# A change to a kernel

A Trainium2 kernel in Tile for eight cores. Each change is traced through the code before it is run; then its result is given, and at the end why.

## The reference

~~~python
import numpy as np
import jax
import jax.numpy as jnp
def _softmax(x, axis=-1):
    return jax.nn.softmax(x, axis=axis)
def _gelu(x):
    return jax.nn.gelu(x, approximate=True)
def _silu(x):
    return jax.nn.silu(x)
def _sigmoid(x):
    return jax.nn.sigmoid(x)
def _layernorm(x, axis=-1, eps=1e-05):
    m = jnp.mean(x, axis=axis, keepdims=True)
    v = jnp.var(x, axis=axis, keepdims=True)
    return (x - m) / jnp.sqrt(v + eps)
def _scatter_add(tgt, idx, src, axis=0):
    return tgt.at[idx].add(src)
def _segment_sum(src, seg, n):
    return jax.ops.segment_sum(src, seg, n)
kernel_name = 'mk_adj_resnorm_d1_adj_r2_9131c3'
def setup_float32(seed: int=0):
    np.random.seed(seed)
    _w = jnp.asarray
    def _rec_inputs():
        import jax
        import jax.numpy as jnp
        _gk = jax.random.key(0)
        x = -0.0005963 + 1.001 * jax.random.normal(jax.random.fold_in(_gk, 1), (2048, 256), jnp.float32)
        _a = jax.random.bernoulli(jax.random.fold_in(_gk, 2), 0.00390625, (2048, 2048))
        _af = _a.astype(jnp.float32)
        adj = _af
        return (x, adj)
    x, adj = _rec_inputs()
    def _L0_gnn_setup():
        import jax, jax.numpy as jnp
        import numpy as np
        N = 3072
        D_IN = 256
        D_OUT = 256
        DENSITY = 0.005
        key = jax.random.key(0)
        ks = jax.random.split(key, 12)
        x = jax.random.normal(ks[0], (N, D_IN), dtype=jnp.float32)
        adj_a = (jax.random.uniform(ks[1], (N, N)) < DENSITY).astype(jnp.float32)
        adj_b = (jax.random.uniform(ks[2], (N, N)) < DENSITY).astype(jnp.float32)
        W_sa = jax.random.normal(ks[3], (D_IN, D_OUT), dtype=jnp.float32) * (1.414 / np.sqrt(D_IN + D_OUT))
        a_sa = jax.random.normal(ks[4], (1, 2 * D_OUT), dtype=jnp.float32) * (1.414 / np.sqrt(1 + 2 * D_OUT))
        stdv = 1.0 / np.sqrt(D_OUT)
        W_gcnb = jax.random.uniform(ks[5], (D_IN, D_OUT), minval=-stdv, maxval=stdv, dtype=jnp.float32)
        b_gcnb = jax.random.uniform(ks[6], (D_OUT,), minval=-stdv, maxval=stdv, dtype=jnp.float32)
        s = 1.0 / np.sqrt(2 * D_IN)
        Wa = jax.random.uniform(ks[7], (1, 2 * D_IN), minval=-s, maxval=s, dtype=jnp.float32)
        ba = jax.random.uniform(ks[8], (1,), minval=-s, maxval=s, dtype=jnp.float32)
        Wb = jax.random.uniform(ks[9], (1, 2 * D_IN), minval=-s, maxval=s, dtype=jnp.float32)
        bb = jax.random.uniform(ks[10], (1,), minval=-s, maxval=s, dtype=jnp.float32)
        return {'x': x, 'adj_a': adj_a, 'adj_b': adj_b, 'W_sa': W_sa, 'a_sa': a_sa, 'W_gcnb': W_gcnb, 'b_gcnb': b_gcnb, 'Wa': Wa, 'ba': ba, 'Wb': Wb, 'bb': bb}
    _L0_gnn_all = _L0_gnn_setup()
    _L0_gnn_in = {k: v for k, v in _L0_gnn_all.items() if k in ('W_sa', 'a_sa', 'W_gcnb', 'b_gcnb', 'Wa', 'ba', 'Wb', 'bb')}
    del _L0_gnn_all
    return {'x': x, 'adj': adj, 'L0_gnn_W_sa': _L0_gnn_in['W_sa'], 'L0_gnn_a_sa': _L0_gnn_in['a_sa'], 'L0_gnn_W_gcnb': _L0_gnn_in['W_gcnb'], 'L0_gnn_b_gcnb': _L0_gnn_in['b_gcnb'], 'L0_gnn_Wa': _L0_gnn_in['Wa'], 'L0_gnn_ba': _L0_gnn_in['ba'], 'L0_gnn_Wb': _L0_gnn_in['Wb'], 'L0_gnn_bb': _L0_gnn_in['bb']}
def reference_float32(x, adj, L0_gnn_W_sa, L0_gnn_a_sa, L0_gnn_W_gcnb, L0_gnn_b_gcnb, L0_gnn_Wa, L0_gnn_ba, L0_gnn_Wb, L0_gnn_bb):
    import jax
    import jax.numpy as jnp
    def _L0_gnn_ref(x, adj_a, adj_b, W_sa, a_sa, W_gcnb, b_gcnb, Wa, ba, Wb, bb):
        import jax, jax.numpy as jnp
        import numpy as np
        N = 3072
        D_IN = 256
        D_OUT = 256
        DENSITY = 0.005
        type_sum_a = adj_a @ x
        type_sum_b = adj_b @ x
        attn_a = jax.nn.sigmoid(jnp.concatenate([type_sum_a, x], axis=1) @ Wa.T + ba)
        attn_b = jax.nn.sigmoid(jnp.concatenate([type_sum_b, x], axis=1) @ Wb.T + bb)
        h = x @ W_sa
        Hd = h.shape[1]
        s_left = h @ a_sa[0, :Hd]
        s_right = h @ a_sa[0, Hd:]
        scores = s_left[:, None] + s_right[None, :]
        e = jnp.where(adj_a != 0, jnp.exp(-jax.nn.leaky_relu(scores, 0.01)), 0.0)
        attn = e / (jnp.sum(e, axis=1, keepdims=True) + 1e-05)
        x_a = attn @ h
        x_b = adj_b @ (x @ W_gcnb) + b_gcnb
        return jax.nn.sigmoid(attn_a * x_a + attn_b * x_b)
    x = _layernorm(x + _L0_gnn_ref(x, adj, adj, L0_gnn_W_sa, L0_gnn_a_sa, L0_gnn_W_gcnb, L0_gnn_b_gcnb, L0_gnn_Wa, L0_gnn_ba, L0_gnn_Wb, L0_gnn_bb), axis=-1)
    return x
_drawn_inputs = setup_float32
def setup_float32(seed=0):
    import zlib
    import numpy as np
    out = dict(_drawn_inputs(seed))
    spreads = {}
    factors = {'L0_gnn_a_sa': 2.762, 'L0_gnn_b_gcnb': 8.0, 'L0_gnn_Wa': 2.769}
    for name, (base, spread) in spreads.items():
        noise = np.random.default_rng([zlib.crc32(name.encode()), seed]).standard_normal(out[name].shape)
        drawn = base * np.exp(spread * noise) if base else spread * noise
        out[name] = jnp.asarray(drawn.astype(out[name].dtype))
    for name, factor in factors.items():
        out[name] = (out[name] * factor).astype(out[name].dtype)
    return out
def setup_inputs():
    return {k: jnp.asarray(v).astype(jnp.bfloat16) for k, v in setup_float32(0).items()}
def reference(**inputs):
    out = reference_float32(**{k: v.astype(jnp.float32) for k, v in inputs.items()})
    return jax.tree.map(lambda v: v.astype(jnp.bfloat16), out)
~~~

## The kernel

This version passes the check below.

~~~python
import concourse.bass as bass
import concourse.tile as tile
from concourse import mybir
from concourse.masks import make_identity
F32 = mybir.dt.float32
BF = mybir.dt.bfloat16
ALU = mybir.AluOpType
ACTF = mybir.ActivationFunctionType
ENG = mybir.EngineType
GROUPS = [list(range(8))]
XS = 272
def input_shard_spec():
    return {
        "adj": (("core_a", "core_b", "hbm"), None),
        "x": (("core_a", "core_b", "hbm"), None),
    }
def kernel(tc, ins, outs):
    nc = tc.nc
    x, adj = ins["x"], ins["adj"]
    W, a = ins["L0_gnn_W_sa"], ins["L0_gnn_a_sa"]
    Wg, bg = ins["L0_gnn_W_gcnb"], ins["L0_gnn_b_gcnb"]
    Wa, ba, Wb, bb = ins["L0_gnn_Wa"], ins["L0_gnn_ba"], ins["L0_gnn_Wb"], ins["L0_gnn_bb"]
    out = outs[0]
    with (
        tc.sbuf_pool(name="const", bufs=1) as cp,
        tc.sbuf_pool(name="work", bufs=2) as wp,
        tc.psum_pool(name="ps_tr", bufs=2) as ptr,
        tc.psum_pool(name="ps_acc", bufs=1) as pacc,
        tc.manual_schedule(engines={ENG.PE, ENG.SP}),
    ):
        xo = cp.tile([128, 2, 256], BF, name="xo")
        W_sb = cp.tile([128, 2, 256], BF, name="W_sb")
        adj_sb = [cp.tile([128, 2048], BF, name=f"adj{t}") for t in range(2)]
        Wg_sb = cp.tile([128, 2, 256], BF, name="Wg_sb")
        a_row = cp.tile([1, 512], BF, name="a_row")
        wrow = cp.tile([8, 128], BF, name="wrow")
        brow = cp.tile([1, 258], BF, name="brow")
        adj_v = adj.rearrange("(p t) j -> t p j", t=2)
        nc.sync.dma_start(out=xo[:], in_=x.rearrange("(p t) d -> p t d", t=2))
        nc.sync.dma_start(out=W_sb[:], in_=W.rearrange("(k p) o -> p k o", p=128))
        nc.sync.dma_start(out=adj_sb[0][:], in_=adj_v[0])
        nc.scalar.dma_start(out=a_row[:], in_=a[:, :])
        for l, w in enumerate((Wa, Wb)):
            nc.scalar.dma_start(out=wrow[4 * l : 4 * l + 4, :], in_=w.rearrange("o (h f) -> (o h) f", h=4))
        nc.scalar.dma_start(out=brow[:, 0:256], in_=bg.rearrange("(o f) -> o f", o=1))
        nc.scalar.dma_start(out=brow[:, 256:257], in_=ba.rearrange("(o f) -> o f", o=1))
        nc.scalar.dma_start(out=brow[:, 257:258], in_=bb.rearrange("(o f) -> o f", o=1))
        ident = cp.tile([128, 128], BF, name="ident")
        make_identity(nc, ident[:])
        identf = cp.tile([24, 24], F32, name="identf")
        nc.vector.tensor_copy(out=identf[:], in_=ident[0:24, 0:24])
        ones = cp.tile([1, 128], BF, name="ones")
        nc.vector.memset(ones[:], 1.0)
        mhalf = cp.tile([128, 1], F32, name="mhalf")
        nc.vector.memset(mhalf[:], -0.5)
        lneps = cp.tile([128, 1], F32, name="lneps")
        nc.vector.memset(lneps[:], 1e-5)
        xe = cp.tile([128, 8, 2, XS], BF, name="xe")
        rows_all = cp.tile([24, 256], F32, name="rows_all")
        y_all = [cp.tile([128, 8, 256], BF, name=f"y_all{t}") for t in range(2)]
        with tc.collective(
            replica_groups=GROUPS,
            shared_outs=[xe[:], rows_all[:], y_all[0][:], y_all[1][:]],
            sems=5,
        ) as cc:
            for t in range(2):
                inc = cc.remote_dma_broadcast_einops(
                    xe[:, :, t, 0:256], xo[:, t, :], remote_sem=cc.sems[t], repeat="R p d -> S p R d")
                cc.wait_inc(cc.sems[t], inc, acquire=[xe[:, :, t, 0:256]])
            nc.sync.dma_start(out=adj_sb[1][:], in_=adj_v[1])
            nc.sync.dma_start(out=Wg_sb[:], in_=Wg.rearrange("(k p) o -> p k o", p=128))
            z_ps = pacc.tile([128, 512], F32, name="z_ps")
            nc.tensor.matmul(z_ps[:], lhsT=ones[:], rhs=a_row[:], start=True, stop=True)
            w32 = cp.tile([128, 2, 2], F32, name="w32")
            junk = cp.tile([128, 256], F32, name="junk")
            for l in (1, 0):
                for k in range(2):
                    nc.vector.scalar_tensor_tensor(
                        out=junk[:], in0=W_sb[:, k, :], scalar=1.0, in1=z_ps[:, l * 256 : (l + 1) * 256],
                        op0=ALU.mult, op1=ALU.mult, accum_out=w32[:, k, l : l + 1],
                    )
            mps = pacc.tile([128, 512], F32, name="mps")
            wT = pacc.tile([128, 2, 2, 2], BF, name="tps")
            nc.tensor.transpose(wT[:].rearrange("p l h k -> p (l h k)"), wrow[:], ident[0:8, 0:8])
            cols = cp.tile([128, 2, 2, 3], BF, name="cols")
            nc.vector.tensor_copy(out=cols[:, 1, :, 1:3], in_=wT[:, :, 0, :].rearrange("p l k -> p k l"))
            nc.vector.tensor_copy(out=cols[:, 0, :, 0:2], in_=wT[:, :, 1, :].rearrange("p l k -> p k l"))
            nc.vector.tensor_copy(out=cols[:, 1, :, 0:1], in_=w32[:, :, 1:2])
            nc.vector.tensor_copy(out=cols[:, 0, :, 2:3], in_=w32[:, :, 0:1])
            wlB = cp.tile([128, 2, 128], BF, name="wlB")
            nc.vector.tensor_copy(out=wlB[:], in_=w32[:, :, 0:1].to_broadcast([128, 2, 128]))
            xoT_ps = ptr.tile([128, 2, 2, 128], BF, name="aT_ps")
            xoT = cp.tile([128, 2, 2, 128], BF, name="xoT")
            for k in range(2):
                for t in range(2):
                    nc.tensor.transpose(xoT_ps[:, k, t, :], xo[:, t, k * 128 : (k + 1) * 128], ident[:])
            nc.scalar.copy(out=xoT[:], in_=xoT_ps[:])
            for k in range(2):
                nc.tensor.matmul(mps[0:3, 0:256], lhsT=cols[:, 1, k, :], rhs=xoT[:, k].rearrange("p t i -> p (t i)"),
                                 start=(k == 0), stop=(k == 1))
            rows = cp.tile([3, 256], F32, name="rows")
            nc.vector.tensor_copy(out=rows[:], in_=mps[0:3, 0:256])
            inc = cc.remote_dma_broadcast_einops(
                rows_all[:], rows[:], remote_sem=cc.sems[2], repeat="R a f -> S (R a) f")
            cc.wait_inc(cc.sems[2], inc, acquire=[rows_all[:]])
            slB = pacc.tile([128, 2, 128], F32, name="slB")
            for k in range(2):
                nc.tensor.matmul(slB[:].rearrange("p t i -> p (t i)"), lhsT=wlB[:, k],
                                 rhs=xoT[:, k].rearrange("p t i -> p (t i)"), start=(k == 0), stop=(k == 1))
            for t in range(2):
                for k in range(2):
                    nc.tensor.matmul(mps[:, 320 + t : 321 + t], lhsT=xoT[:, k, t, :], rhs=cols[:, 0, k, 2:3],
                                     start=(t == 0 and k == 0), stop=(k == 1), skip_group_check=True)
            el = cp.tile([128, 2], F32, name="el")
            nc.scalar.activation(out=el[:], in_=mps[:, 320:322], func=ACTF.Exp, scale=0.01)
            eps = cp.tile([128, 2], F32, name="eps")
            nc.vector.tensor_scalar(out=eps[:], in0=el[:], scalar1=1e-5, scalar2=None, op0=ALU.mult)
            aT, eT, E1 = {}, {}, {}
            xq = cp.tile([128, 8, 2, XS], BF, name="xq")
            nb = cp.tile([128, 2, 8], F32, name="nb")
            q = cp.tile([128, 2, 8], F32, name="q")
            def transposes(t, g):
                ps = ptr.tile([128, 4, 2, 128], BF, name="aT_ps")
                aT[t, g] = cp.tile([128, 4, 2, 128], BF, name=f"aT{t}{g}")
                for r4 in range(4):
                    r = g * 4 + r4
                    for b in range(2):
                        nc.tensor.transpose(
                            ps[:, r4, b, :],
                            adj_sb[t][:, r * 256 : (r + 1) * 256].rearrange("p (q b) -> p b q", b=2)[:, b, :],
                            ident[:])
                nc.scalar.copy(out=aT[t, g][:], in_=ps[:])
            def weights(t, g):
                E1[t, g] = cp.tile([128, 4, 2, 128], BF, name=f"E{t}{g}")
                eT[t, g] = cp.tile([128, 4, 2, 128], BF, name=f"eT{t}{g}")
                for r4 in range(4):
                    for b in range(2):
                        nc.scalar.activation(out=E1[t, g][:, r4, b, :], in_=slB[:, t, :], func=ACTF.Exp,
                                             scale=-0.99, bias=nb[:, b, g * 4 + r4 : g * 4 + r4 + 1])
                nc.vector.scalar_tensor_tensor(out=eT[t, g][:], in0=aT[t, g][:], scalar=0.0, in1=E1[t, g][:],
                                               op0=ALU.not_equal, op1=ALU.min)
            def scale_x(g):
                for r in range(4 * g, 4 * g + 4):
                    for b in range(2):
                        nc.vector.tensor_scalar(out=xq[:, r, b, 0:256], in0=xe[:, r, b, 0:256],
                                                scalar1=q[:, b, r : r + 1], scalar2=None, op0=ALU.mult)
            ts_ps = {}
            u_ps = {}
            def type_sum(t, g):
                if g == 0:
                    ts_ps[t] = pacc.tile([128, 258], F32, name="ts_ps")
                ps = ts_ps[t]
                for b in range(2):
                    for r4 in range(4):
                        nc.tensor.matmul(ps[:], lhsT=aT[t, g][:, r4, b, :], rhs=xe[:, g * 4 + r4, b, 0:258],
                                         start=(g == 0 and r4 == 0 and b == 0), stop=False, skip_group_check=True)
                if g == 1:
                    for k in range(2):
                        nc.tensor.matmul(ps[:, 256:258], lhsT=xoT[:, k, t, :], rhs=cols[:, 0, k, 0:2],
                                         start=False, stop=False, skip_group_check=True)
                    nc.tensor.matmul(ps[:, 256:258], lhsT=ones[:], rhs=brow[:, 256:258],
                                     start=False, stop=True, skip_group_check=True)
            def attend(t, g):
                if g == 0:
                    u_ps[t] = pacc.tile([128, 257], F32, name="u_ps")
                for r4 in range(4):
                    for b in range(2):
                        nc.tensor.matmul(u_ps[t][:], lhsT=eT[t, g][:, r4, b, :], rhs=xq[:, g * 4 + r4, b, 0:257],
                                         start=(g == 0 and r4 == 0 and b == 0),
                                         stop=(g == 1 and r4 == 3 and b == 1), skip_group_check=True)
            att2, tT, zz = {}, {}, {}
            def gcn_head(t):
                att = wp.tile([128, 2], F32, name="att")
                nc.scalar.activation(out=att[:], in_=ts_ps[t][:, 256:258], func=ACTF.Tanh, scale=0.5)
                att2[t] = wp.tile([128, 2], F32, name="att2")
                nc.vector.tensor_scalar(out=att2[t][:], in0=att[:], scalar1=0.5, scalar2=0.5, op0=ALU.mult, op1=ALU.add)
                tsb = wp.tile([128, 257], BF, name="tsb")
                nc.vector.tensor_scalar(out=tsb[:, 0:256], in0=ts_ps[t][:, 0:256], scalar1=att2[t][:, 1:2],
                                        scalar2=None, op0=ALU.mult)
                nc.vector.tensor_copy(out=tsb[:, 256:257], in_=att2[t][:, 1:2])
                return tsb
            def gcn_tail(t, tsb):
                tp = pacc.tile([128, 3, 128], BF, name="tps")
                for k in range(2):
                    nc.tensor.transpose(tp[:, k, :], tsb[:, k * 128 : (k + 1) * 128], ident[:])
                nc.tensor.transpose(tp[0:1, 2, :], tsb[:, 256:257], ident[:])
                tT[t] = wp.tile([128, 2, 128], BF, name="tT")
                tR = wp.tile([1, 128], BF, name="tR")
                nc.scalar.copy(out=tT[t][:], in_=tp[:, 0:2, :])
                nc.scalar.copy(out=tR[:], in_=tp[0:1, 2, :])
                zz[t] = pacc.tile([128, 256], F32, name="z_ps")
                nc.tensor.matmul(zz[t][:], lhsT=tR[:], rhs=brow[:, 0:256], start=True, stop=False)
                for k in range(2):
                    nc.tensor.matmul(zz[t][:], lhsT=tT[t][:, k, :], rhs=Wg_sb[:, k, :], start=False, stop=False)
            def finish(t):
                den = wp.tile([128, 1], F32, name="den")
                nc.vector.tensor_scalar(out=den[:], in0=u_ps[t][:, 256:257], scalar1=eps[:, t : t + 1],
                                        scalar2=None, op0=ALU.add)
                rden = wp.tile([128, 1], F32, name="rden")
                nc.vector.reciprocal(out=rden[:], in_=den[:])
                us = wp.tile([128, 256], BF, name="us")
                nc.vector.tensor_scalar(out=us[:], in0=u_ps[t][:, 0:256], scalar1=rden[:], scalar2=att2[t][:, 0:1],
                                        op0=ALU.mult, op1=ALU.mult)
                tp = pacc.tile([128, 2, 128], BF, name="tps")
                for k in range(2):
                    nc.tensor.transpose(tp[:, k, :], us[:, k * 128 : (k + 1) * 128], ident[:])
                uT = wp.tile([128, 2, 128], BF, name="uT")
                nc.vector.tensor_copy(out=uT[:], in_=tp[:])
                for k in range(2):
                    nc.tensor.matmul(zz[t][:], lhsT=uT[:, k, :], rhs=W_sb[:, k, :], start=False, stop=(k == 1))
                st = wp.tile([128, 2, 6], F32, name="st")
                y = wp.tile([128, 256], F32, name="y")
                th = wp.tile([128, 256], F32, name="th")
                for h in range(2):
                    s = slice(h * 128, (h + 1) * 128)
                    nc.scalar.activation(out=th[:, s], in_=zz[t][:, s], func=ACTF.Tanh, scale=0.5)
                    nc.vector.scalar_tensor_tensor(out=y[:, s], in0=th[:, s], scalar=0.5, in1=xo[:, t, s],
                                                   op0=ALU.mult, op1=ALU.add)
                    nc.vector.bn_stats(out=st[:, h, :], in_=y[:, s])
                mv = wp.tile([128, 2], F32, name="mv")
                nc.vector.bn_aggr(out=mv[:], in_=st[:])
                ve = wp.tile([128, 1], F32, name="ve")
                nc.vector.tensor_scalar(out=ve[:], in0=mv[:, 1:2], scalar1=1e-5, scalar2=None, op0=ALU.add)
                rstd = wp.tile([128, 1], F32, name="rstd")
                nc.gpsimd.tensor_tensor(out=rstd[:], in0=ve[:], in1=mhalf[:], op=ALU.pow)
                yo = wp.tile([128, 256], BF, name="yo")
                nc.vector.tensor_scalar(out=yo[:], in0=y[:], scalar1=mv[:, 0:1], scalar2=rstd[:],
                                        op0=ALU.subtract, op1=ALU.mult)
                inc = cc.remote_dma_broadcast_einops(
                    y_all[t][:], yo[:], remote_sem=cc.sems[3 + t], repeat="R p d -> S p R d")
                cc.wait_inc(cc.sems[3 + t], inc, acquire=[y_all[t][:]])
                nc.sync.dma_start(out=out.rearrange("(r p t) d -> t p r d", r=8, t=2)[t], in_=y_all[t][:])
            transposes(0, 0)
            transposes(0, 1)
            rT = mps[:, 256:304].rearrange("p (t r a) -> p t r a", t=2, a=3)
            for t in range(2):
                nc.tensor.transpose(mps[:, 256 + 24 * t : 280 + 24 * t], rows_all[:, t * 128 : (t + 1) * 128], identf[:])
            nc.vector.tensor_scalar(out=nb[:], in0=rT[:, :, :, 0], scalar1=-0.99, scalar2=None, op0=ALU.mult)
            nc.scalar.activation(out=q[:], in_=rT[:, :, :, 0], func=ACTF.Exp, scale=-0.01)
            nc.vector.tensor_copy(out=xe[:, :, :, 256:258].rearrange("p r t a -> p t r a"), in_=rT[:, :, :, 1:3])
            nc.vector.tensor_copy(out=xq[:, :, :, 256:257].rearrange("p r t a -> p t (r a)"), in_=q[:])
            weights(0, 0)
            scale_x(0)
            weights(0, 1)
            scale_x(1)
            type_sum(0, 0)
            type_sum(0, 1)
            tsb0 = gcn_head(0)
            transposes(1, 0)
            transposes(1, 1)
            weights(1, 0)
            weights(1, 1)
            attend(0, 0)
            gcn_tail(0, tsb0)
            attend(0, 1)
            type_sum(1, 0)
            finish(0)
            type_sum(1, 1)
            tsb1 = gcn_head(1)
            attend(1, 0)
            gcn_tail(1, tsb1)
            attend(1, 1)
            finish(1)
~~~

## The check

Each version is built for the chip and then run in the instruction-level simulator with its race detector on. The run must end, and the outputs must be finite and agree with the reference within bounds. A version can fail by a data race, a semaphore race, a deadlock, NaN or inf, wrong values, a read of memory that it has not written, or a refusal by the build. The simulator fills memory that was never written with NaN and refuses most reads of bytes that still belong to an earlier tile. Tile gives a tile its slot at its first write; tiles of one tag take their slots in the order in which the code first writes them, while other ready work may be reordered; a deadlock over slots is found when the kernel is built.

## Change 1, to the kernel above

~~~diff
--- before.py
+++ after.py
@@ -8,7 +8,8 @@
 ACTF = mybir.ActivationFunctionType
 ENG = mybir.EngineType
 GROUPS = [list(range(8))]
-XS = 272
+GS = 264
+HS = 258
 def input_shard_spec():
     return {
         "adj": (("core_a", "core_b", "hbm"), None),
@@ -30,63 +31,60 @@
     ):
         xo = cp.tile([128, 2, 256], BF, name="xo")
         W_sb = cp.tile([128, 2, 256], BF, name="W_sb")
-        adj_sb = [cp.tile([128, 2048], BF, name=f"adj{t}") for t in range(2)]
         Wg_sb = cp.tile([128, 2, 256], BF, name="Wg_sb")
+        adj_sb = [[cp.tile([128, 1024], BF, name=f"adj{t}{g}") for g in range(2)] for t in range(2)]
         a_row = cp.tile([1, 512], BF, name="a_row")
         wrow = cp.tile([8, 128], BF, name="wrow")
         brow = cp.tile([1, 258], BF, name="brow")
-        adj_v = adj.rearrange("(p t) j -> t p j", t=2)
+        adj_v = adj.rearrange("(p t) (g j) -> t g p j", t=2, g=2)
         nc.sync.dma_start(out=xo[:], in_=x.rearrange("(p t) d -> p t d", t=2))
+        nc.scalar.dma_start(out=a_row[:], in_=a[:, :])
         nc.sync.dma_start(out=W_sb[:], in_=W.rearrange("(k p) o -> p k o", p=128))
-        nc.sync.dma_start(out=adj_sb[0][:], in_=adj_v[0])
-        nc.scalar.dma_start(out=a_row[:], in_=a[:, :])
-        for l, w in enumerate((Wa, Wb)):
-            nc.scalar.dma_start(out=wrow[4 * l : 4 * l + 4, :], in_=w.rearrange("o (h f) -> (o h) f", h=4))
-        nc.scalar.dma_start(out=brow[:, 0:256], in_=bg.rearrange("(o f) -> o f", o=1))
-        nc.scalar.dma_start(out=brow[:, 256:257], in_=ba.rearrange("(o f) -> o f", o=1))
-        nc.scalar.dma_start(out=brow[:, 257:258], in_=bb.rearrange("(o f) -> o f", o=1))
+        nc.sync.dma_start(out=Wg_sb[:], in_=Wg.rearrange("(k p) o -> p k o", p=128))
+        for t in range(2):
+            for g in range(2):
+                nc.sync.dma_start(out=adj_sb[t][g][:], in_=adj_v[t, g])
         ident = cp.tile([128, 128], BF, name="ident")
         make_identity(nc, ident[:])
-        identf = cp.tile([24, 24], F32, name="identf")
-        nc.vector.tensor_copy(out=identf[:], in_=ident[0:24, 0:24])
+        for l, w in enumerate((Wa, Wb)):
+            nc.gpsimd.dma_start(out=wrow[4 * l : 4 * l + 4, :], in_=w.rearrange("o (h f) -> (o h) f", h=4))
+        nc.sync.dma_start(out=brow[:, 0:256], in_=bg.rearrange("(o f) -> o f", o=1))
+        nc.sync.dma_start(out=brow[:, 256:257], in_=ba.rearrange("(o f) -> o f", o=1))
+        nc.sync.dma_start(out=brow[:, 257:258], in_=bb.rearrange("(o f) -> o f", o=1))
         ones = cp.tile([1, 128], BF, name="ones")
         nc.vector.memset(ones[:], 1.0)
         mhalf = cp.tile([128, 1], F32, name="mhalf")
         nc.vector.memset(mhalf[:], -0.5)
-        lneps = cp.tile([128, 1], F32, name="lneps")
-        nc.vector.memset(lneps[:], 1e-5)
-        xe = cp.tile([128, 8, 2, XS], BF, name="xe")
-        rows_all = cp.tile([24, 256], F32, name="rows_all")
+        my_g = [cp.tile([128, GS], BF, name=f"my_g{t}") for t in range(2)]
+        my_h = [cp.tile([128, HS], BF, name=f"my_h{t}") for t in range(2)]
+        all_g = [cp.tile([128, 8, GS], BF, name=f"all_g{t}") for t in range(2)]
+        all_h = [cp.tile([128, 8, HS], BF, name=f"all_h{t}") for t in range(2)]
         y_all = [cp.tile([128, 8, 256], BF, name=f"y_all{t}") for t in range(2)]
+        for t in range(2):
+            nc.vector.memset(my_g[t][:, 256:GS], 0.0)
+            nc.vector.memset(my_h[t][:, 256:HS], 0.0)
+        warm = cp.tile([128, 1], F32, name="warm")
+        nc.scalar.activation(out=warm[:], in_=mhalf[:], func=ACTF.Exp)
         with tc.collective(
             replica_groups=GROUPS,
-            shared_outs=[xe[:], rows_all[:], y_all[0][:], y_all[1][:]],
-            sems=5,
+            shared_outs=[t[:] for t in (*all_g, *all_h, *y_all)],
+            sems=6,
         ) as cc:
-            for t in range(2):
-                inc = cc.remote_dma_broadcast_einops(
-                    xe[:, :, t, 0:256], xo[:, t, :], remote_sem=cc.sems[t], repeat="R p d -> S p R d")
-                cc.wait_inc(cc.sems[t], inc, acquire=[xe[:, :, t, 0:256]])
-            nc.sync.dma_start(out=adj_sb[1][:], in_=adj_v[1])
-            nc.sync.dma_start(out=Wg_sb[:], in_=Wg.rearrange("(k p) o -> p k o", p=128))
-            z_ps = pacc.tile([128, 512], F32, name="z_ps")
-            nc.tensor.matmul(z_ps[:], lhsT=ones[:], rhs=a_row[:], start=True, stop=True)
+            def spread(sem, every, mine):
+                inc = cc.remote_dma_broadcast_einops(every, mine, remote_sem=cc.sems[sem], repeat="R p d -> S p R d")
+                cc.wait_inc(cc.sems[sem], inc, acquire=[every])
+            aB = pacc.tile([128, 512], F32, name="misc")
+            nc.tensor.matmul(aB[:], lhsT=ones[:], rhs=a_row[:], start=True, stop=True)
             w32 = cp.tile([128, 2, 2], F32, name="w32")
             junk = cp.tile([128, 256], F32, name="junk")
             for l in (1, 0):
                 for k in range(2):
                     nc.vector.scalar_tensor_tensor(
-                        out=junk[:], in0=W_sb[:, k, :], scalar=1.0, in1=z_ps[:, l * 256 : (l + 1) * 256],
+                        out=junk[:], in0=W_sb[:, k, :], scalar=1.0, in1=aB[:, l * 256 : (l + 1) * 256],
                         op0=ALU.mult, op1=ALU.mult, accum_out=w32[:, k, l : l + 1],
                     )
-            mps = pacc.tile([128, 512], F32, name="mps")
-            wT = pacc.tile([128, 2, 2, 2], BF, name="tps")
-            nc.tensor.transpose(wT[:].rearrange("p l h k -> p (l h k)"), wrow[:], ident[0:8, 0:8])
-            cols = cp.tile([128, 2, 2, 3], BF, name="cols")
-            nc.vector.tensor_copy(out=cols[:, 1, :, 1:3], in_=wT[:, :, 0, :].rearrange("p l k -> p k l"))
-            nc.vector.tensor_copy(out=cols[:, 0, :, 0:2], in_=wT[:, :, 1, :].rearrange("p l k -> p k l"))
-            nc.vector.tensor_copy(out=cols[:, 1, :, 0:1], in_=w32[:, :, 1:2])
-            nc.vector.tensor_copy(out=cols[:, 0, :, 2:3], in_=w32[:, :, 0:1])
+            wr = cp.tile([128, 2, 1], BF, name="wr")
+            nc.vector.tensor_copy(out=wr[:], in_=w32[:, :, 1:2])
             wlB = cp.tile([128, 2, 128], BF, name="wlB")
             nc.vector.tensor_copy(out=wlB[:], in_=w32[:, :, 0:1].to_broadcast([128, 2, 128]))
             xoT_ps = ptr.tile([128, 2, 2, 128], BF, name="aT_ps")
@@ -94,126 +92,104 @@
             for k in range(2):
                 for t in range(2):
                     nc.tensor.transpose(xoT_ps[:, k, t, :], xo[:, t, k * 128 : (k + 1) * 128], ident[:])
-            nc.scalar.copy(out=xoT[:], in_=xoT_ps[:])
+            nc.scalar.copy(out=xoT[:, 0], in_=xoT_ps[:, 0])
+            nc.vector.tensor_copy(out=xoT[:, 1], in_=xoT_ps[:, 1])
+            G = [pacc.tile([128, 260], F32, name=f"G{t}") for t in range(2)]
+            U = [pacc.tile([128, 260], F32, name=f"U{t}") for t in range(2)]
+            def own(ps, c, t, cols, first):
+                n = cols.shape[-1]
+                for k in range(2):
+                    nc.tensor.matmul(ps[:, c : c + n], lhsT=xoT[:, k, t, :], rhs=cols[:, k, :],
+                                     start=(first and k == 0), stop=(k == 1), skip_group_check=True)
+            wT = pacc.tile([128, 2, 2, 2], BF, name="tps")
+            cols = cp.tile([128, 2, 2, 2], BF, name="cols")
+            q = cp.tile([128, 2], F32, name="q")
+            for t in range(2):
+                own(G[t], 0, t, Wg_sb, True)
+            nc.scalar.copy(out=my_g[0][:, 0:256], in_=G[0][:, 0:256])
+            nc.scalar.copy(out=my_g[1][:, 0:256], in_=G[1][:, 0:256])
+            for t in range(2):
+                own(U[t], 256, t, wr, True)
+            for t in range(2):
+                own(U[t], 0, t, W_sb, False)
+                nc.scalar.activation(out=q[:, t : t + 1], in_=U[t][:, 256:257], func=ACTF.Exp, scale=-0.01)
+                nc.vector.tensor_scalar(out=my_g[0][:, 260 + 2 * t : 262 + 2 * t].bitcast(F32), in0=U[t][:, 256:257],
+                                        scalar1=-0.99, scalar2=None, op0=ALU.mult)
+            nc.tensor.transpose(wT[:].rearrange("p l h k -> p (l h k)"), wrow[:], ident[0:8, 0:8])
+            nc.vector.tensor_copy(out=cols[:].rearrange("p h k l -> p l h k"), in_=wT[:])
+            for t in range(2):
+                own(G[t], 256, t, cols[:, 0], False)
+                nc.vector.tensor_copy(out=my_g[t][:, 256:258], in_=G[t][:, 256:258])
+            for t in range(2):
+                nc.vector.tensor_scalar(out=my_h[t][:, 0:256], in0=U[t][:, 0:256], scalar1=q[:, t : t + 1],
+                                        scalar2=None, op0=ALU.mult)
+                nc.vector.tensor_copy(out=my_h[t][:, 256:257], in_=q[:, t : t + 1])
+            for t in range(2):
+                spread(t, all_g[t][:], my_g[t][:])
+            for t in range(2):
+                spread(2 + t, all_h[t][:], my_h[t][:])
+            slB = pacc.tile([128, 260], F32, name="misc")
             for k in range(2):
-                nc.tensor.matmul(mps[0:3, 0:256], lhsT=cols[:, 1, k, :], rhs=xoT[:, k].rearrange("p t i -> p (t i)"),
-                                 start=(k == 0), stop=(k == 1))
-            rows = cp.tile([3, 256], F32, name="rows")
-            nc.vector.tensor_copy(out=rows[:], in_=mps[0:3, 0:256])
-            inc = cc.remote_dma_broadcast_einops(
-                rows_all[:], rows[:], remote_sem=cc.sems[2], repeat="R a f -> S (R a) f")
-            cc.wait_inc(cc.sems[2], inc, acquire=[rows_all[:]])
-            slB = pacc.tile([128, 2, 128], F32, name="slB")
-            for k in range(2):
-                nc.tensor.matmul(slB[:].rearrange("p t i -> p (t i)"), lhsT=wlB[:, k],
-                                 rhs=xoT[:, k].rearrange("p t i -> p (t i)"), start=(k == 0), stop=(k == 1))
-            for t in range(2):
-                for k in range(2):
-                    nc.tensor.matmul(mps[:, 320 + t : 321 + t], lhsT=xoT[:, k, t, :], rhs=cols[:, 0, k, 2:3],
-                                     start=(t == 0 and k == 0), stop=(k == 1), skip_group_check=True)
+                nc.tensor.matmul(slB[:, 0:256], lhsT=wlB[:, k], rhs=xoT[:, k].rearrange("p t i -> p (t i)"),
+                                 start=(k == 0), stop=(k == 1), skip_group_check=True)
+            wl = wlB[:, :, 0:1]
+            for t in range(2):
+                own(slB, 256 + t, t, wl, False)
             el = cp.tile([128, 2], F32, name="el")
-            nc.scalar.activation(out=el[:], in_=mps[:, 320:322], func=ACTF.Exp, scale=0.01)
+            nc.scalar.activation(out=el[:], in_=slB[:, 256:258], func=ACTF.Exp, scale=0.01)
             eps = cp.tile([128, 2], F32, name="eps")
             nc.vector.tensor_scalar(out=eps[:], in0=el[:], scalar1=1e-5, scalar2=None, op0=ALU.mult)
-            aT, eT, E1 = {}, {}, {}
-            xq = cp.tile([128, 8, 2, XS], BF, name="xq")
-            nb = cp.tile([128, 2, 8], F32, name="nb")
-            q = cp.tile([128, 2, 8], F32, name="q")
-            def transposes(t, g):
-                ps = ptr.tile([128, 4, 2, 128], BF, name="aT_ps")
-                aT[t, g] = cp.tile([128, 4, 2, 128], BF, name=f"aT{t}{g}")
+            aT = [[cp.tile([128, 4, 2, 128], BF, name=f"aT{b}{g}") for g in range(2)] for b in range(2)]
+            E1 = [[cp.tile([128, 4, 2, 128], BF, name=f"E{b}{g}") for g in range(2)] for b in range(2)]
+            eT = [[cp.tile([128, 4, 2, 128], BF, name=f"eT{b}{g}") for g in range(2)] for b in range(2)]
+            for t in range(2):
+                for g in range(2):
+                    ps = ptr.tile([128, 2, 4, 128], BF, name="aT_ps")
+                    for b in range(2):
+                        for r in range(4):
+                            nc.tensor.transpose(
+                                ps[:, b, r, :],
+                                adj_sb[t][g][:, r * 256 : (r + 1) * 256].rearrange("p (q b) -> p b q", b=2)[:, b, :],
+                                ident[:])
+                    nc.scalar.copy(out=aT[0][g][:, :, t, :], in_=ps[:, 0])
+                    nc.vector.tensor_copy(out=aT[1][g][:, :, t, :], in_=ps[:, 1])
+            def weights(b, g):
                 for r4 in range(4):
-                    r = g * 4 + r4
-                    for b in range(2):
-                        nc.tensor.transpose(
-                            ps[:, r4, b, :],
-                            adj_sb[t][:, r * 256 : (r + 1) * 256].rearrange("p (q b) -> p b q", b=2)[:, b, :],
-                            ident[:])
-                nc.scalar.copy(out=aT[t, g][:], in_=ps[:])
-            def weights(t, g):
-                E1[t, g] = cp.tile([128, 4, 2, 128], BF, name=f"E{t}{g}")
-                eT[t, g] = cp.tile([128, 4, 2, 128], BF, name=f"eT{t}{g}")
+                    nb = all_g[0][:, g * 4 + r4, 260:264].bitcast(F32)
+                    nc.scalar.activation(out=E1[b][g][:, r4].rearrange("p t i -> p (t i)"), in_=slB[:, 0:256],
+                                         func=ACTF.Exp, scale=-0.99, bias=nb[:, b : b + 1])
+                nc.vector.scalar_tensor_tensor(out=eT[b][g][:], in0=aT[b][g][:], scalar=0.0, in1=E1[b][g][:],
+                                               op0=ALU.not_equal, op1=ALU.min)
+            Gs = [pacc.tile([128, 260], F32, name=f"G{t}") for t in range(2)]
+            Us = [pacc.tile([128, 260], F32, name=f"U{t}") for t in range(2)]
+            def mm(ps, w, v, n, t, b, g, first, last):
                 for r4 in range(4):
-                    for b in range(2):
-                        nc.scalar.activation(out=E1[t, g][:, r4, b, :], in_=slB[:, t, :], func=ACTF.Exp,
-                                             scale=-0.99, bias=nb[:, b, g * 4 + r4 : g * 4 + r4 + 1])
-                nc.vector.scalar_tensor_tensor(out=eT[t, g][:], in0=aT[t, g][:], scalar=0.0, in1=E1[t, g][:],
-                                               op0=ALU.not_equal, op1=ALU.min)
-            def scale_x(g):
-                for r in range(4 * g, 4 * g + 4):
-                    for b in range(2):
-                        nc.vector.tensor_scalar(out=xq[:, r, b, 0:256], in0=xe[:, r, b, 0:256],
-                                                scalar1=q[:, b, r : r + 1], scalar2=None, op0=ALU.mult)
-            ts_ps = {}
-            u_ps = {}
-            def type_sum(t, g):
-                if g == 0:
-                    ts_ps[t] = pacc.tile([128, 258], F32, name="ts_ps")
-                ps = ts_ps[t]
-                for b in range(2):
-                    for r4 in range(4):
-                        nc.tensor.matmul(ps[:], lhsT=aT[t, g][:, r4, b, :], rhs=xe[:, g * 4 + r4, b, 0:258],
-                                         start=(g == 0 and r4 == 0 and b == 0), stop=False, skip_group_check=True)
-                if g == 1:
-                    for k in range(2):
-                        nc.tensor.matmul(ps[:, 256:258], lhsT=xoT[:, k, t, :], rhs=cols[:, 0, k, 0:2],
-                                         start=False, stop=False, skip_group_check=True)
-                    nc.tensor.matmul(ps[:, 256:258], lhsT=ones[:], rhs=brow[:, 256:258],
-                                     start=False, stop=True, skip_group_check=True)
-            def attend(t, g):
-                if g == 0:
-                    u_ps[t] = pacc.tile([128, 257], F32, name="u_ps")
-                for r4 in range(4):
-                    for b in range(2):
-                        nc.tensor.matmul(u_ps[t][:], lhsT=eT[t, g][:, r4, b, :], rhs=xq[:, g * 4 + r4, b, 0:257],
-                                         start=(g == 0 and r4 == 0 and b == 0),
-                                         stop=(g == 1 and r4 == 3 and b == 1), skip_group_check=True)
-            att2, tT, zz = {}, {}, {}
-            def gcn_head(t):
+                    nc.tensor.matmul(ps[:, 0:n], lhsT=w[b][g][:, r4, t, :], rhs=v[b][:, g * 4 + r4, 0:n],
+                                     start=(first and r4 == 0), stop=(last and r4 == 3), skip_group_check=True)
+            att2 = [cp.tile([128, 2], F32, name=f"att2{t}") for t in range(2)]
+            zg = [cp.tile([128, 256], F32, name=f"zg{t}") for t in range(2)]
+            def gcn(t):
+                own(Gs[t], 256, t, cols[:, 1], False)
+                nc.tensor.matmul(Gs[t][:, 0:258], lhsT=ones[:], rhs=brow[:], start=False, stop=True, skip_group_check=True)
                 att = wp.tile([128, 2], F32, name="att")
-                nc.scalar.activation(out=att[:], in_=ts_ps[t][:, 256:258], func=ACTF.Tanh, scale=0.5)
-                att2[t] = wp.tile([128, 2], F32, name="att2")
+                nc.scalar.activation(out=att[:], in_=Gs[t][:, 256:258], func=ACTF.Tanh, scale=0.5)
                 nc.vector.tensor_scalar(out=att2[t][:], in0=att[:], scalar1=0.5, scalar2=0.5, op0=ALU.mult, op1=ALU.add)
-                tsb = wp.tile([128, 257], BF, name="tsb")
-                nc.vector.tensor_scalar(out=tsb[:, 0:256], in0=ts_ps[t][:, 0:256], scalar1=att2[t][:, 1:2],
+                nc.vector.tensor_scalar(out=zg[t][:], in0=Gs[t][:, 0:256], scalar1=att2[t][:, 1:2],
                                         scalar2=None, op0=ALU.mult)
-                nc.vector.tensor_copy(out=tsb[:, 256:257], in_=att2[t][:, 1:2])
-                return tsb
-            def gcn_tail(t, tsb):
-                tp = pacc.tile([128, 3, 128], BF, name="tps")
-                for k in range(2):
-                    nc.tensor.transpose(tp[:, k, :], tsb[:, k * 128 : (k + 1) * 128], ident[:])
-                nc.tensor.transpose(tp[0:1, 2, :], tsb[:, 256:257], ident[:])
-                tT[t] = wp.tile([128, 2, 128], BF, name="tT")
-                tR = wp.tile([1, 128], BF, name="tR")
-                nc.scalar.copy(out=tT[t][:], in_=tp[:, 0:2, :])
-                nc.scalar.copy(out=tR[:], in_=tp[0:1, 2, :])
-                zz[t] = pacc.tile([128, 256], F32, name="z_ps")
-                nc.tensor.matmul(zz[t][:], lhsT=tR[:], rhs=brow[:, 0:256], start=True, stop=False)
-                for k in range(2):
-                    nc.tensor.matmul(zz[t][:], lhsT=tT[t][:, k, :], rhs=Wg_sb[:, k, :], start=False, stop=False)
             def finish(t):
                 den = wp.tile([128, 1], F32, name="den")
-                nc.vector.tensor_scalar(out=den[:], in0=u_ps[t][:, 256:257], scalar1=eps[:, t : t + 1],
-                                        scalar2=None, op0=ALU.add)
-                rden = wp.tile([128, 1], F32, name="rden")
-                nc.vector.reciprocal(out=rden[:], in_=den[:])
-                us = wp.tile([128, 256], BF, name="us")
-                nc.vector.tensor_scalar(out=us[:], in0=u_ps[t][:, 0:256], scalar1=rden[:], scalar2=att2[t][:, 0:1],
-                                        op0=ALU.mult, op1=ALU.mult)
-                tp = pacc.tile([128, 2, 128], BF, name="tps")
-                for k in range(2):
-                    nc.tensor.transpose(tp[:, k, :], us[:, k * 128 : (k + 1) * 128], ident[:])
-                uT = wp.tile([128, 2, 128], BF, name="uT")
-                nc.vector.tensor_copy(out=uT[:], in_=tp[:])
-                for k in range(2):
-                    nc.tensor.matmul(zz[t][:], lhsT=uT[:, k, :], rhs=W_sb[:, k, :], start=False, stop=(k == 1))
+                nc.vector.tensor_scalar(out=den[:], in0=Us[t][:, 256:257], scalar1=eps[:, t : t + 1],
+                                        scalar2=att2[t][:, 0:1], op0=ALU.add, op1=ALU.divide)
                 st = wp.tile([128, 2, 6], F32, name="st")
+                z = wp.tile([128, 256], F32, name="z")
                 y = wp.tile([128, 256], F32, name="y")
                 th = wp.tile([128, 256], F32, name="th")
-                for h in range(2):
-                    s = slice(h * 128, (h + 1) * 128)
-                    nc.scalar.activation(out=th[:, s], in_=zz[t][:, s], func=ACTF.Tanh, scale=0.5)
+                hs = [slice(h * 128, (h + 1) * 128) for h in range(2)]
+                for s in hs:
+                    nc.vector.scalar_tensor_tensor(out=z[:, s], in0=Us[t][:, s], scalar=den[:], in1=zg[t][:, s],
+                                                   op0=ALU.divide, op1=ALU.add)
+                    nc.scalar.activation(out=th[:, s], in_=z[:, s], func=ACTF.Tanh, scale=0.5)
+                for h, s in enumerate(hs):
                     nc.vector.scalar_tensor_tensor(out=y[:, s], in0=th[:, s], scalar=0.5, in1=xo[:, t, s],
                                                    op0=ALU.mult, op1=ALU.add)
                     nc.vector.bn_stats(out=st[:, h, :], in_=y[:, s])
@@ -226,38 +202,21 @@
                 yo = wp.tile([128, 256], BF, name="yo")
                 nc.vector.tensor_scalar(out=yo[:], in0=y[:], scalar1=mv[:, 0:1], scalar2=rstd[:],
                                         op0=ALU.subtract, op1=ALU.mult)
-                inc = cc.remote_dma_broadcast_einops(
-                    y_all[t][:], yo[:], remote_sem=cc.sems[3 + t], repeat="R p d -> S p R d")
-                cc.wait_inc(cc.sems[3 + t], inc, acquire=[y_all[t][:]])
+                spread(4 + t, y_all[t][:], yo[:])
                 nc.sync.dma_start(out=out.rearrange("(r p t) d -> t p r d", r=8, t=2)[t], in_=y_all[t][:])
-            transposes(0, 0)
-            transposes(0, 1)
-            rT = mps[:, 256:304].rearrange("p (t r a) -> p t r a", t=2, a=3)
-            for t in range(2):
-                nc.tensor.transpose(mps[:, 256 + 24 * t : 280 + 24 * t], rows_all[:, t * 128 : (t + 1) * 128], identf[:])
-            nc.vector.tensor_scalar(out=nb[:], in0=rT[:, :, :, 0], scalar1=-0.99, scalar2=None, op0=ALU.mult)
-            nc.scalar.activation(out=q[:], in_=rT[:, :, :, 0], func=ACTF.Exp, scale=-0.01)
-            nc.vector.tensor_copy(out=xe[:, :, :, 256:258].rearrange("p r t a -> p t r a"), in_=rT[:, :, :, 1:3])
-            nc.vector.tensor_copy(out=xq[:, :, :, 256:257].rearrange("p r t a -> p t (r a)"), in_=q[:])
-            weights(0, 0)
-            scale_x(0)
-            weights(0, 1)
-            scale_x(1)
-            type_sum(0, 0)
-            type_sum(0, 1)
-            tsb0 = gcn_head(0)
-            transposes(1, 0)
-            transposes(1, 1)
-            weights(1, 0)
-            weights(1, 1)
-            attend(0, 0)
-            gcn_tail(0, tsb0)
-            attend(0, 1)
-            type_sum(1, 0)
-            finish(0)
-            type_sum(1, 1)
-            tsb1 = gcn_head(1)
-            attend(1, 0)
-            gcn_tail(1, tsb1)
-            attend(1, 1)
-            finish(1)
+            for b in range(2):
+                for g in range(2):
+                    weights(b, g)
+            for b in range(2):
+                for g in range(2):
+                    for t in range(2):
+                        mm(Gs[t], aT, all_g, 258, t, b, g, b == 0 and g == 0, False)
+            for t in range(2):
+                gcn(t)
+            for g in range(2):
+                for t in range(2):
+                    mm(Us[t], eT, all_h, 257, t, 0, g, g == 0, False)
+            for t in range(2):
+                for g in range(2):
+                    mm(Us[t], eT, all_h, 257, t, 1, g, False, g == 1)
+                finish(t)
~~~

### Trace

1. Hunks in order.
- Constants: `XS` goes; `GS = 264`, `HS = 258` come.
- Loads: `adj_sb` becomes four [128,1024] tiles. `wrow` moves to the GpSimd queue and `brow` to SP. `identf` and `lneps` go.
- New SBUF tiles: `my_g`, `my_h`, `all_g`, `all_h`, `warm`. `xe`, `rows_all` go. `sems=6`.
- Setup: `aB` and later `slB` under PSUM tag `misc`; `wr`, new `cols` [128,2,2,2]; `own` writes `G{t}`, `U{t}`.
- Each core now projects its own rows and broadcasts x@Wg and q*(x@W), with -0.99*s_right as raw fp32 in columns 260:264.
- `aT`, `E1`, `eT` are indexed [b][g]; `Gs`, `Us` reuse tags `G{t}`, `U{t}`.
- `gcn`, `finish` are shortened, with `ALU.divide`; the tail order is new.

2. PSUM space. `ptr` has tag `aT_ps` with two slots, so 2 banks. `pacc` has `misc`, `G0`, `G1`, `U0`, `U1`, `tps`, one each. The total is 8 banks, exactly the size. The largest tiles are 512 fp32 = 2 KiB, and `ps` of 2*4*128 bf16 = 2 KiB. It fits.

3. Slot reuse on one-slot tags. `misc`: `aB` is written by one matmul and read by four DVE ops; `slB` is first written later on PE, and those readers need only `W_sb` and `aB`. `G0`: readers of the old tile are the copies into `my_g[0]`, which do not depend on later PE work. `U0`: readers are `q`, the -0.99 product and `my_h`. None waits on `Gs` or `Us`. `aT_ps`: `xoT_ps`, then four `ps`, each drained by one ACT and one DVE copy. No slot cycle forms.

4. Accumulate bits in `G[t]`. `own(G[t], 0, t, Wg_sb, True)`: k=0 has start, clears the bank's bits and overwrites columns 0:256; k=1 adds. `own(G[t], 256, t, cols[:, 0], False)`: k=0 without start finds columns 256:258 clear and overwrites; k=1 adds. The Trainium skill's PSUM page allows this: start on the first matmul of the bank only, disjoint columns afterwards.

5. The same for `U[t]`: the single column 256 comes first with start, then columns 0:256 without. `cols.shape[-1]` is 1 for `wr`, 256 for `W_sb`. For `slB`: 0:256 with start at k=0, then columns 256 and 257 through `wl = wlB[:, :, 0:1]`, whose bits are clear. All three overwrite first and add second.

6. Bits in `Gs[t]`. Start holds only for b=0, g=0, r4=0, over columns 0:258. The next 15 matmuls add, the two of `own(Gs[t], 256, ...)` add, and `brow` over 0:258 adds. In `Us[t]`, start is at b=0, g=0, r4=0 over 0:257; the last, b=1, g=1, r4=3, adds. No second start falls in either bank.

7. Do two engines read one bank at once? `xoT_ps` and `ps` are read half by ACT and half by DVE, and `U[t][:, 256:257]` is read by both. That would collide if unordered, but both accesses are to one tile, and Tile serializes two engines' accesses to a bank of one tensor. PE's write of `G[t]` 256:258 beside ACT's copy of 0:256 is ordered likewise.

8. Weight layout. Row of `wrow` is 4l+2h+k, so `wT` is (l,h,k). `cols[:].rearrange("p h k l -> p l h k")` receives it. h=0 multiplies the type sum, h=1 own x; `cols[:, 0]` goes into the broadcast and `cols[:, 1]` is added locally. That matches `concatenate([type_sum, x])`.

9. Adjacency layout. `adj_v[t, g]` holds columns g*1024 on; r=0, g=0, b=1 takes odd columns 1..255 of rank 0; r=3, g=1 takes 1792..2047, rank 7. `aT[b][g][:, r, t, :]` pairs with `all_g[b][:, g*4+r4]`, whose partition q is row 2q+b of that rank. Indices agree for a middle trip too: b=0, g=1, r4=1 is rank 5, even rows.

10. Bytes of the broadcast. `my_g[0]`: 0:256 by ACT, 256:258 by DVE, 258:260 by the memset, 260:264 by the two fp32 products. `my_g[1]`: 258:264 stay zero. `my_h[t]`: 0:256, 256, and 257 zero. Nothing unwritten is sent. Each `spread` has its own index 0..5 of `sems=6`, and every receiver buffer is acquired whole.

11. The bitcast. Columns 260:264 start at byte 520; in `all_g[0]` rank r starts at 528r+520, a multiple of 4. Thus [128,2] fp32 results, column b, and `bias=nb[:, b : b + 1]` picks -0.99*s_right of row 2q+b. Alignment satisfies the SBUF rule. Can those halves trip a NaN test? The low 16 bits of an fp32 read as bf16 are sometimes a NaN pattern. Only the DMA sees them as bf16; no matmul reads past column 257 (`n` is 258 or 257). Whether a DMA's payload is tested for finiteness is not shown by the printed lines, so this stays as a residual risk.

12. Softmax algebra. exp(-leaky_relu(s)) = exp(-0.01s)*min(1, exp(-0.99s)). `eT` is min(mask, E1); `q` carries exp(-0.01 s_right); the left factor cancels and `eps` is 1e-5*exp(0.01 s_left), from `slB[:, 256:258]`. `E1[b][g][:, r4]` flattened is (t i), as is `slB[:, 0:256]`. Column 256 of `all_h` is q, so `Us[:, 256]` is the row sum.

13. The tail. `den` = (sum+eps)/att_a, and z = U/den + `zg`, with `zg` = att_b*(adj@(x Wg)+b). This equals the reference. Could att_a be zero? 0.5*tanh(v/2)+0.5 reaches 0 in fp32 near v = -17. With about 8 neighbours, v has a spread of some 3.4, so that is far out for 2048 rows. Empty rows give den = eps/att_a, positive.

14. Legality. `scalar_tensor_tensor` in `finish` has one PSUM input, `Us`, and `zg` in SBUF; the scalar does not count. `ALU.divide` on VectorE: the skill names a hardware divide ALU op, but not this operand form, a small doubt. GpSimd's new DMAs are plain; no dtype changes anywhere in a DMA.

15. Cross-core order. Each core sends `my_g`, waits, sends the next; all cores run the same sequence and no send needs a later receipt. SP's remaining store of `y_all[t]` follows its own wait. Rounding of x@Wg and x@W to bf16 replaces rounding of `tsb` and `us`, a comparable error before a sigmoid and layernorm.

16. Weighing. No certain fault was met. The riskiest new access is the fp32 bias packed in bf16 columns 260:264, closed by `my_g[0][:, 260 + 2 * t : 262 + 2 * t].bitcast(F32)` being written before `spread(0, ...)`. The leftover doubts are a finiteness test on that payload and acceptance of divide. The forecast is a pass.

Verdict before the run: it passes the check (chance of passing: 80 in 100).

### Result

The version produced NaN or inf.

~~~text
concourse.bass_interp.WorkerFailure: Worker process crashed during simulation: 5 (exit code 1), 6 (exit code 1)
Worker 5 raised bass_rust.NonfiniteError: my_g0_140 has 1 nan elements, 0.002959280303030303%
(The other workers' errors are in this exception's `raised`, and on stderr.)
~~~

## Trying a fix

Step 11 left this open. `my_g0_140` is `my_g[0]`; 0.00295928% is 1 of its 128*264 bf16 elements, so one low half of a bitcast fp32 is a NaN pattern. The product must travel as finite bf16 numbers; two-part numbers serve in any view.

~~~diff
--- before.py
+++ after.py
@@ -114,6 +114,8 @@
                 own(U[t], 0, t, W_sb, False)
                 nc.scalar.activation(out=q[:, t : t + 1], in_=U[t][:, 256:257], func=ACTF.Exp, scale=-0.01)
-                nc.vector.tensor_scalar(out=my_g[0][:, 260 + 2 * t : 262 + 2 * t].bitcast(F32), in0=U[t][:, 256:257],
+                nc.vector.tensor_scalar(out=my_g[0][:, 260 + t : 261 + t], in0=U[t][:, 256:257],
                                         scalar1=-0.99, scalar2=None, op0=ALU.mult)
+                nc.vector.scalar_tensor_tensor(out=my_g[0][:, 262 + t : 263 + t], in0=U[t][:, 256:257], scalar=-0.99,
+                                               in1=my_g[0][:, 260 + t : 261 + t], op0=ALU.mult, op1=ALU.subtract)
             nc.tensor.transpose(wT[:].rearrange("p l h k -> p (l h k)"), wrow[:], ident[0:8, 0:8])
             nc.vector.tensor_copy(out=cols[:].rearrange("p h k l -> p l h k"), in_=wT[:])
@@ -154,9 +156,11 @@
                     nc.scalar.copy(out=aT[0][g][:, :, t, :], in_=ps[:, 0])
                     nc.vector.tensor_copy(out=aT[1][g][:, :, t, :], in_=ps[:, 1])
+            nb = cp.tile([128, 8, 2], F32, name="nb")
+            nc.vector.scalar_tensor_tensor(out=nb[:], in0=all_g[0][:, :, 260:262], scalar=1.0,
+                                           in1=all_g[0][:, :, 262:264], op0=ALU.mult, op1=ALU.add)
             def weights(b, g):
                 for r4 in range(4):
-                    nb = all_g[0][:, g * 4 + r4, 260:264].bitcast(F32)
                     nc.scalar.activation(out=E1[b][g][:, r4].rearrange("p t i -> p (t i)"), in_=slB[:, 0:256],
-                                         func=ACTF.Exp, scale=-0.99, bias=nb[:, b : b + 1])
+                                         func=ACTF.Exp, scale=-0.99, bias=nb[:, g * 4 + r4, b : b + 1])
                 nc.vector.scalar_tensor_tensor(out=eT[b][g][:], in0=aT[b][g][:], scalar=0.0, in1=E1[b][g][:],
                                                op0=ALU.not_equal, op1=ALU.min)
~~~

Columns 260:264 now hold two rounded products and their two remainders, all finite bf16, and no bitcast is left. Their fp32 sum keeps about 16 bits, ample for the exponent. The new tile `nb` takes 64 bytes per partition and waits for `all_g[0]` as the bias reads did. `ALU.divide` and the later reads have not yet been shown to pass; they are the main remaining risk. Chance of passing: 84 in 100.

The patched version stopped with an error in the simulator.

~~~text
concourse.bass_interp.WorkerFailure: Worker process crashed during simulation: 1 (exit code 1), 4 (exit code 1), 6 (exit code 1), 7 (exit code 1), 8 (exit code 1)
Worker 1 raised NotImplementedError: DVE TensorScalarPtr wait:S[PE_88]>=122 out=[dt.float32@den_393_set:[[1, 128], [1, 1]]] in=[dt.float32@U0_297_set+256:[[260, 128], [1, 1]], dt.float32@eps_235_set:[[2, 128], [1, 1]], dt.float32@att20_299_set:[[2, 128], [1, 1]]] op0=AluOpType.add reverse0=False op1=AluOpType.divide reverse1=False apply_transpose=False is_tensor_scalar_addr=False is_scalar_tensor_tensor=False is_tensor_tensor_scan=False negate_second_output=False  update:S[DVE_88]++1 layer=timed_kernel: divide has no VectorE implementation on trn2 (neuron-cc rejects it); use GpSimd
(The other workers' errors are in this exception's `raised`, and on stderr.)
~~~

### A second try, on top of the first

The first fault is gone: worker 1 now runs as far as `finish(0)`, and no printed line names `my_g0`. A second fault that it hid shows. The message names a DVE instruction that writes `den_393_set` from column 256 of `U0_297_set`, with `eps_235_set` and `att20_299_set` as scalars, op0 add and op1 divide, and says that VectorE on trn2 has no divide. That is the `den` line, whose `op1=ALU.divide` change 1 brought in; step 14 held only a small doubt. The `z` line has the same slip in `op0=ALU.divide`. The repair must form (U/(sum+eps))*att_a with supported operations: add, `nc.vector.reciprocal` as the original kernel had it, then multiplications. GpSimd cannot read `Us` from PSUM. The other workers' messages are not printed; theirs are likely the same.

~~~diff
--- before.py
+++ after.py
@@ -184,5 +184,10 @@
                 den = wp.tile([128, 1], F32, name="den")
                 nc.vector.tensor_scalar(out=den[:], in0=Us[t][:, 256:257], scalar1=eps[:, t : t + 1],
-                                        scalar2=att2[t][:, 0:1], op0=ALU.add, op1=ALU.divide)
+                                        scalar2=None, op0=ALU.add)
+                rden = wp.tile([128, 1], F32, name="rden")
+                nc.vector.reciprocal(out=rden[:], in_=den[:])
+                ra = wp.tile([128, 1], F32, name="ra")
+                nc.vector.tensor_scalar(out=ra[:], in0=rden[:], scalar1=att2[t][:, 0:1],
+                                        scalar2=None, op0=ALU.mult)
                 st = wp.tile([128, 2, 6], F32, name="st")
                 z = wp.tile([128, 256], F32, name="z")
@@ -191,6 +196,6 @@
                 hs = [slice(h * 128, (h + 1) * 128) for h in range(2)]
                 for s in hs:
-                    nc.vector.scalar_tensor_tensor(out=z[:, s], in0=Us[t][:, s], scalar=den[:], in1=zg[t][:, s],
-                                                   op0=ALU.divide, op1=ALU.add)
+                    nc.vector.scalar_tensor_tensor(out=z[:, s], in0=Us[t][:, s], scalar=ra[:], in1=zg[t][:, s],
+                                                   op0=ALU.mult, op1=ALU.add)
                     nc.scalar.activation(out=th[:, s], in_=z[:, s], func=ACTF.Tanh, scale=0.5)
                 for h, s in enumerate(hs):
~~~

No `ALU.divide` is left, and add, mult and reciprocal in these forms all occur in the passing kernel. The denominator stays positive even for an empty row, because `eps` is positive, and att_a is now a factor. Two [128,1] tiles with two slots each are added, a trivial space cost. The final broadcasts, the values against the reference and the race report are still unseen; their code follows the passing kernel closely, so a pass is likely. Chance of passing: 88 in 100.

The patched version passed the check.

The pass confirms both repairs together; it was not run on a chip. The second patch cures the divide fault. The first only quiets the finiteness test, since the fp32 was finite, and gives up raw fp32 for two bf16 parts. The first try's "must travel as finite bf16 numbers" is too strict: a tile declared F32, like `rows` in the passing kernel, carries fp32 without that test reading its halves as bf16. The second forecast's "in these forms all occur in the passing kernel" is false for `scalar=ra[:]`: there every `scalar_tensor_tensor` has an immediate scalar.

## Why change 1 failed

The first rule comes from the message: the tile is tested for NaN in the dtype of the view that reads it, bf16 for the send's `my_g[t][:]`, whatever view wrote it. A core packs 2*128 = 256 fp32 words, and 254 of the 65536 patterns of a low half are bf16 NaN, so about one NaN per core is expected if those bits are spread evenly. Before the change `rows`, an F32 tile, carried the scores.

The second rule comes from the second run: VectorE on trn2 has no divide, whether it is op0 or op1. The message adds that neuron-cc rejects it, so this fault, unlike the first, is not one of the simulator's check alone. Before the change `finish` used `nc.vector.reciprocal` and multiplied.

On a chip only the checker objects: the send keeps one dtype, so bytes move unchanged, and `.bitcast(F32)` reads the same finite word back. Not run.

The trace in hindsight. Step 11 reached the first fault but left the payload test as "a residual risk" and never counted: with about one NaN expected per core, eight cores make a failure nearly certain.

Step 16 then called the access closed by write order before `spread(0, ...)`, which answers unwritten bytes and says nothing about finiteness.

Step 15 is false in "Each core sends `my_g`, waits, sends the next": `cc.wait_inc` only declares the gain and holds no engine; later uses of the acquired buffer wait.

Step 14 raised the second fault as "a small doubt" about `ALU.divide`. The first failure hid it, and the second run settled it: the operation is refused. The skill's mention of a hardware divide step inside reciprocal did not show that a kernel may name divide as an operation. The patched version has neither the bitcast nor a divide.

To carry over. When fp32 words are packed by bitcast into a bf16 tile that is then broadcast, count the low halves: 254 of 65536 patterns are bf16 NaN, and this simulator tests what is read in the dtype of the view that reads it, which is bf16 where the send takes no bitcast. On VectorE of trn2, write a division as reciprocal and multiply.
